# A change to a kernel

A Trainium2 kernel in raw Bass. Each change is traced through the code before it is run; then its result is given, and at the end why.

## The inputs

From the reference program:

~~~python
kernel_name = 'mk_recurrent_d2_jaxref_r4_3d0aa8'
~~~

The reference program's inputs, by name, type and shape:

~~~text
L0_attn_x: float32 [4, 2048, 256]
L0_attn_Ws: float32 [16, 256]
L0_attn_bs: float32 [16]
L0_attn_Wi: float32 [16, 256]
L0_attn_bi: float32 [16]
L0_attn_Wo: float32 [256, 16]
L0_attn_bo: float32 [256]
L0_attn_Wg: float32 [256, 256]
L0_attn_bg: float32 [256]
L0_attn_ln_w: float32 [256]
L0_attn_ln_b: float32 [256]
L0_attn_A: float32 [16, 16]
L0_ffn_Win: float32 [256, 64]
L0_ffn_bin_: float32 [64]
L0_ffn_W1: float32 [64, 16]
L0_ffn_b1: float32 [64, 16]
L0_ffn_W2: float32 [64, 16]
L0_ffn_b2: float32 [64]
L0_ffn_Wout: float32 [64, 256]
L0_ffn_bout: float32 [256]
L1_attn_Wq: float32 [256, 256]
L1_attn_bq: float32 [256]
L1_attn_Wk: float32 [256, 256]
L1_attn_bk: float32 [256]
L1_attn_Wv: float32 [256, 256]
L1_attn_bv: float32 [256]
L1_ffn_wg: float32 [256, 8]
L1_ffn_w1: float32 [8, 256, 1024]
L1_ffn_b1: float32 [8, 1024]
L1_ffn_w2: float32 [8, 1024, 256]
L1_ffn_b2: float32 [8, 256]
~~~

## The kernel

This version passes the check below. Parts that the changes do not touch are left out, as marked.

~~~python
from contextlib import ExitStack
import concourse.bass as bass
from concourse import mybir
P = 128
B, S, D = 4, 2048, 256
KD = D // P
N = B * S
NT = S // P
M, INNER = 64, 16
NR = INNER // 2
NS = 16
GRP = 32
L = 16
SWEEPS = 3
NCH = S // L
CPT = P // L
BANK = 512
H, DK = 16, 16
E, TOPK = 8, 2
HID = 1024
HT = HID // P
CAP = TOPK * N // E
# ... lines 23 to 25 left out
EPS = 1e-5
FIRST = 4
# ... lines 28 to 36 left out
I32 = mybir.dt.int32
# ... lines 38 to 41 left out
AX = mybir.AxisListType
# ... lines 43 to 74 left out
def laid_out(a):
    import numpy as np
    def rows(w):
        return w.reshape(KD, P, -1).transpose(1, 0, 2).reshape(P, -1)
# ... lines 79 to 82 left out
    first = np.zeros((P, W_ALL), np.float32)
# ... lines 84 to 95 left out
    for at, name in ((W_W1, "L0_ffn_W1"), (W_B1, "L0_ffn_b1"), (W_W2, "L0_ffn_W2")):
# ... lines 97 to 101 left out
        first[r, W_BS] = a["L0_attn_bs"]
        first[r, W_BI] = a["L0_attn_bi"]
# ... lines 104 to 114 left out
def program(nc, args):
    v = Shared()
    v.consts, v.x, v.first_w, v.raw_w, v.late_w, v.ew1, v.ew2, v.eb2, v.out = args
    v.xn3_dram = nc.dram_tensor("xn3_rows", [N, D + E], F32, kind="Internal").ap()
    v.y_dram = nc.dram_tensor("expert_sums", [N + CAP, D], F32, kind="Internal").ap()
    stack = ExitStack()
    with stack:
        def sb(name, shape, dt=F32, at=stack):
            return at.enter_context(nc.sbuf_tensor(name, shape, dt))
        v.sem = lambda name: stack.enter_context(nc.semaphore(name))
        v.x_first = v.sem("x_first")
        v.x_in = v.sem("x_in")
        v.cst = sb("cst", [P, C_ALL])
        v.ident = v.cst[:, C_ID:C_ID + P]
        v.ones = v.cst[:, C_ONE:C_ONE + P]
        v.iota = v.cst[:, C_IOTA:C_IOTA + P]
        v.prod_st = sb("prod_st", [P, NT, B * D])
        v.x_st = sb("x_st", [P, NT, B * D])
        v.logit_st = sb("logit_st", [P, B, NT, E])
        v.b1t = sb("b1t", [P, (E + 1) * HT])
        v.late_in = v.sem("late_in")
        front = stack.enter_context(ExitStack())
        late = sb("late", [P, L_B1], at=front)
# ... lines 138 to 141 left out
        v.wo_pad = late[:, L_WO:L_WO + B * D].rearrange("p (b d) -> p b d", b=B)
        v.at_blk = late[:, L_AT:L_AT + P]
        v.h_st = sb("h_st", [P, L, NCH], at=front)
        early = stack.enter_context(ExitStack())
        first = sb("first", [P, W_ALL], at=early)
        v.first = first
        v.wu = first[:, W_WU:W_WU + KD * P].rearrange("p (k n) -> p k n", k=KD)
        v.wgate = first[:, W_WG:W_WG + KD * D].rearrange("p (k d) -> p k d", k=KD)
        v.win2 = first[:, W_WIN:W_WIN + KD * P].rearrange("p (k m) -> p k m", k=KD)
        v.woa = first[:, W_WOA:W_WOA + D]
        v.bgate = first[:, W_BG:W_BG + D]
        v.w1c = first[:, W_W1:W_W1 + NR]
        v.u_bias = sb("u_bias", [P, 1], at=early)
        v.bb = sb("bb", [P, NR], at=early)
        v.nbb = sb("nbb", [P, NR], at=early)
        v.dsum = sb("dsum", [P, NR, M], at=early)
        v.gconst = sb("gconst", [P, 1], at=early)
# ... lines 159 to 164 stand in the diff
        early.close()
        attend(nc, v)
        front.close()
        with ExitStack() as back:
            v.idx = sb("idx", [P, E * CAP // P + 2 * BLK], I32, at=back)
            v.dst = sb("dst", [P, E * CAP // P + 2 * BLK], I32, at=back)
            v.raw = sb("raw", [P, 2, KD * HID], at=back)
# ... lines 172 to 176 left out
def prepare(nc, v):
    ident, cst = v.ident, v.cst
    with ExitStack() as c:
        def sb(name, shape, dt=F32):
            return c.enter_context(nc.sbuf_tensor(name, shape, dt))
        def psum(name, shape):
            return c.enter_context(nc.psum_tensor(name, shape, F32))
        sem = v.sem
# ... lines 185 to 195 left out
        first = v.first
# ... lines 197 to 207 left out
        u_done = sem("p_u_done")
        g_done = sem("p_g_done")
        k_done = sem("p_k_done")
        bout_step = sem("p_bout_step")
        with nc.Block() as block:
            @block.sync
            def _(sp):
                sp.dma_start(cst[:, :], v.consts).then_inc(cst_in, 16)
# ... lines 216 to 231 stand in the diff
                pool.memset(v.bout3[:, :], 0.0).then_inc(bout_step, 1)
                pool.wait_ge(raw_in, 16)
                pool.tensor_copy(part3[:, 0, :], bout).then_inc(bout_step, 1)
                for n in range(1, 3):
                    pool.wait_ge(bout_step, 2 * n)
                    pool.tensor_tensor(bout, bout, part3[:, n - 1, :], ALU.subtract).then_inc(bout_step, 1)
# ... lines 238 to 243 left out
            def _(pe):
                pe.wait_ge(first_in, 16)
                pe.wait_ge(lnb_ready, 1)
                for k in range(KD):
                    last = pe.matmul(pg[:, 0:D], lnb_b[:, k, :], v.wgate[:, k, :], start=(k == 0), stop=(k == KD - 1))
                last.then_inc(g_done, 1)
                pe.wait_ge(raw_sum, 1)
                for k in range(KD):
                    last = pe.matmul(pu[:, 0:1], wi[:, k, :], lnb[:, k:k + 1], start=(k == 0), stop=(k == KD - 1))
                last.then_inc(u_done, 1)
                pe.wait_ge(wbs_ready, 1)
                pe.matmul(pk[0:M, 0:1], sel[:, :], wbs[:, :], start=True, stop=True).then_inc(k_done, 1)
            @block.vector
            def _(dve):
                link = sem("p_link")
                done = [0]
                def linked(ins):
                    done[0] += 1
                    ins.then_inc(link, 1)
# ... lines 263 to 270 left out
                dve.tensor_tensor(wi, wi, v.wu, ALU.add).then_inc(raw_sum, 1)
# ... lines 272 to 277 left out
                dve.tensor_reduce(wbs[:, :], wb[:, :], AX.X, ALU.add).then_inc(wbs_ready, 1)
# ... lines 279 to 282 left out
                dve.tensor_tensor(v.bgate, v.bgate, pg[:, 0:D], ALU.add)
                for k in range(KD):
                    dve.tensor_scalar(v.wgate[:, k, :], v.wgate[:, k, :], lnw[:, k:k + 1], None, ALU.mult)
                dve.wait_ge(u_done, 1)
                linked(dve.scalar_tensor_tensor(v.u_bias[:, :], pu[:, 0:1], first[:, W_BS:W_BS + 1],
                                                first[:, W_BI:W_BI + 1], ALU.add, ALU.add))
# ... lines 289 to 303 stand in the diff
            body(i, u, 4)
    for i in (NT // 2 - 2, NT // 2 - 1):
        for u in range(2):
# ... lines 307 to 312 stand in the diff
        def psum(name, shape):
# ... lines 314 to 354 stand in the diff
        low_ready = sem("a_low_ready")
        high_ready = sem("a_high_ready")
        kan_done = sem("a_kan_done")
        gT_ready = sem("a_gT_ready")
# ... lines 359 to 523 stand in the diff
                        pe.wait_ge(high_ready, HALF * t + r + 1)
# ... lines 525 to 598 stand in the diff
                pe.nop()
            @block.scalar
            def _(act):
                def sweep(n):
                    for l in range(L):
# ... lines 604 to 631 stand in the diff
    PAIR0 = [0, 4, 7, 9]
    PV = 2 * B - 1
    with ExitStack() as c:
        def sb(name, shape, dt=F32):
            return c.enter_context(nc.sbuf_tensor(name, shape, dt))
        def psum(name, shape):
            return c.enter_context(nc.psum_tensor(name, shape, F32))
        sem = v.sem
        hs = [sb(f"c_hs{n}", [P, CPT, L]) for n in range(2)]
        xn = [sb(f"c_xn{n}", [P, B, D]) for n in range(2)]
        xnT = sb("c_xnT", [P, KD, BANK])
# ... lines 643 to 651 left out
        st = sb("c_st", [P, B, 6])
        mv = sb("c_mv", [P, B, 2])
        ta = sb("c_ta", [P, B])
        r1 = sb("c_r1", [P, B])
        mhalf = sb("c_mhalf", [P, B])
        eps = sb("c_eps", [P, B])
# ... lines 658 to 661 left out
        pT = psum("c_pT", [P, KD, BANK])
# ... lines 663 to 665 left out
        passed = sem("c_passed")
        open_ = sem("c_open")
# ... lines 668 to 674 left out
        stats = sem("c_stats")
        rchain = sem("c_rchain")
        r_ready = sem("c_r_ready")
        xn_ready = sem("c_xn_ready")
        xn_out = [sem(f"c_xn_out{n}") for n in range(2)]
        t_done = sem("c_t_done")
        t_evac = sem("c_t_evac")
# ... lines 682 to 684 left out
        q_done = sem("c_q_done")
# ... lines 686 to 700 left out
        with nc.Block() as block:
            @block.sync
            def _(sp):
                for s in xn_out:
                    sp.sem_inc(s, 16)
                rows = v.xn3_dram.rearrange("(b t p) d -> t p b d", b=B, p=P)
                with sp.Fori(0, NT // 2) as i:
                    for u in range(2):
                        t = 2 * i + u
                        sp.wait_ge(xn_ready, t + 1)
                        sp.dma_start(rows[t][:, :, 0:D], xn[u][:, :, :]).then_inc(xn_out[u], 16)
                for u in range(2):
                    sp.wait_ge(xn_out[u], 16 * NT // 2 + 16)
                sp.wait_ge(lg_out, 16 * NT)
            @block.gpsimd
            def _(pool):
                pool.sem_inc(pv_step, PV + 1)
                for n, (t, value) in enumerate(((mhalf[:, :], -0.5), (eps[:, :], EPS))):
                    pool.memset(t, value).then_inc(open_, 1)
                    pool.wait_ge(open_, n + 1)
                def scale(t):
                    pool.wait_ge(stats, t + 1)
                    pool.tensor_tensor(ta[:, :], mv[:, :, 1], eps[:, :], ALU.add).then_inc(rchain, 1)
                    pool.wait_ge(rchain, t + 1)
                    pool.tensor_tensor(r1[:, :], ta[:, :], mhalf[:, :], ALU.pow).then_inc(r_ready, 1)
                for t in range(3):
                    scale(t)
                def body(i, u, left):
# ... lines 729 to 731 left out
                    for j in range(B):
# ... lines 733 to 737 left out
                        if n:
                            pool.wait_ge(pv_step, steps_through(t - 1) + n)
                            pool.sem_inc(passed, 1)
# ... lines 741 to 743 left out
                        if j:
                            pool.wait_ge(pv_step, steps_through(t - 1) + n)
                            pool.sem_inc(passed, 1)
                            pool.tensor_tensor(o, o, part, ALU.add).then_inc(pv_step, 1)
# ... lines 748 to 752 left out
            def _(dve):
                dve.memset(sc[:, :, :, :], -1e30).then_inc(masked, 1)
                def layer0(t):
                    dve.wait_ge(o_done, t + 1)
                    dve.tensor_tensor(v.prod_st[:, t, :], pX[:, :, :].rearrange("p b d -> p (b d)"),
                                      v.prod_st[:, t, :], ALU.mult).then_inc(op_ready, 1)
                    dve.wait_ge(op_ready, t + 1)
                    dve.tensor_tensor(v.x_st[:, t, :], v.prod_st[:, t, :], v.x_st[:, t, :], ALU.add).then_inc(x1_ready, 1)
                    dve.wait_ge(x1_ready, t + 1)
                    dve.sem_inc(passed, 1)
# ... lines 763 to 766 left out
                    dve.sem_inc(passed, 1)
                    for b in range(B):
                        last = dve.bn_aggr(mv[:, b, :], st[:, b, :])
                    last.then_inc(stats, 1)
                def normalise(t, u, stores):
                    dve.wait_ge(r_ready, t + 1)
                    dve.wait_ge(xn_out[u], 16 * stores + 16)
                    for b in range(B):
                        last = dve.tensor_scalar(xn[u][:, b, :], v.x_st[:, t, b * D:(b + 1) * D],
                                                 mv[:, b, 0:1], r1[:, b:b + 1], ALU.subtract, ALU.mult)
                    last.then_inc(xn_ready, 1)
# ... lines 778 to 783 left out
                for n in range(1, 3):
                    dve.wait_ge(bias_ready, 2 * n - 1)
                    dve.tensor_tensor(rest[:, :], flat if n == 1 else rest[:, :], part3[:, n - 1, :],
                                      ALU.subtract).then_inc(bias_ready, 1)
# ... lines 788 to 838 left out
            def _(act):
# ... lines 840 to 847 left out
                rows = v.xn3_dram.rearrange("(b t p) d -> t p b d", b=B, p=P)
# ... lines 849 to 889 left out
            def _(pe):
# ... lines 891 to 898 left out
                def turn(t, u):
                    pe.wait_ge(xn_ready, t + 1)
                    for kk in range(KD):
                        for b in range(B):
                            last = pe.transpose(pT[:, kk, b * P:(b + 1) * P], xn[u][:, b, kk * P:(kk + 1) * P], ident)
                    last.then_inc(t_done, 1)
# ... lines 905 to 909 left out
                def body(i, u, left):
                    t = 2 * i + u
                    pe.wait_ge(t_evac, t + 1)
                    for n, (dst, done) in enumerate(((pY, q_done), (pX, k_done), (pY, v_done))):
# ... lines 914 to 928 left out
                        for b in range(B):
                            for kk in range(KD):
                                last = pe.matmul(dst[:, b, :], xnT[:, kk, b * P:(b + 1) * P],
                                                 v.wqkv[:, kk, n * D:(n + 1) * D], start=False, stop=(kk == KD - 1),
                                                 skip_group_check=True)
# ... lines 934 to 940 left out
def route(nc, v):
    K2 = TOPK * NG
    NB = 8
    INNER_N = 4
    with ExitStack() as c:
        def sb(name, shape, dt=F32):
            return c.enter_context(nc.sbuf_tensor(name, shape, dt))
        sem = v.sem
# ... lines 949 to 952 left out
        first = sb("d_first", [P, TOPK, NG])
        total = sb("d_total", [P, E, K2])
        within = sb("d_within", [P, E, K2])
        before = sb("d_before", [P, E, K2])
# ... lines 957 to 959 left out
        slot = sb("d_slot", [P, K2])
# ... lines 961 to 993 left out
        counted = iota[:, :, :].unsqueeze(1).broadcast_to([P, NB // INNER_N, P, INNER_N])
        with nc.Block() as block:
            @block.sync
            def _(sp):
                sp.dma_start(v.raw[:, 0, :].rearrange("p (k h) -> p k h", k=KD),
                             v.ew1[0].rearrange("(k p) h -> p k h", p=P)).then_inc(v.w1_in, 16)
                sp.dma_start(v.raw[:, 1, :].rearrange("p (t d) -> p t d", t=HT),
                             v.ew2[0].rearrange("(t p) d -> p t d", p=P)).then_inc(v.w2_in, 16)
# ... lines 1002 to 1090 left out
        def sb(name, shape, dt=F32):
            return c.enter_context(nc.sbuf_tensor(name, shape, dt))
        def psum(name, shape):
            return c.enter_context(nc.psum_tensor(name, shape, F32))
        sem = v.sem
# ... lines 1096 to 1107 left out
        scale = [sb(f"e_scale{n}", [P, 3], I32) for n in range(2)]
# ... lines 1109 to 1124 left out
        pT = psum("e_pT", [P, KD, BANK])
# ... lines 1126 to 1128 left out
        passed = sem("e_passed")
# ... lines 1130 to 1139 left out
        step = sem("e_step")
        scales_ready = sem("e_scales_ready")
        icols = sem("e_icols")
        x_in = [sem(f"e_x_in{n}") for n in range(2)]
        t_done = sem("e_t_done")
# ... lines 1145 to 1158 left out
        STEPS = 8
# ... lines 1160 to 1389 left out
                def turn(u, uses):
                    pe.wait_ge(x_in[u], 16 * BLK * uses)
                    for k in range(KD):
                        for q in range(BLK):
                            last = pe.transpose(pT[:, k, q * P:(q + 1) * P], xg[u][:, q, k * P:(k + 1) * P], v.ident)
                    last.then_inc(t_done, 1)
# ... lines 1396 to 1445 left out
def combine(nc, v):
    with ExitStack() as c:
        def sb(name, shape, dt=F32):
            return c.enter_context(nc.sbuf_tensor(name, shape, dt))
        sem = v.sem
        NB = 8
# ... lines 1452 to 1454 left out
        passed = sem("f_passed")
# ... lines 1456 to 1476 left out
                def body(i, n, left):
                    t = NB * i + n
                    sp.wait_ge(o_ready, t + 1)
                    sp.dma_start(dst[t], ya[n][:, :].rearrange("p (b d) -> p b d", b=B)).then_inc(o_out[n], 16)
                    if left >= AHEAD:
                        m = (n + AHEAD) % NB
                        sp.wait_ge(o_out[m], 16 * (i + (n + AHEAD) // NB) + 16)
                        load(t + AHEAD, m)
# ... lines 1485 to 1488 left out
            def _(act):
                def body(i, n, left):
                    act.wait_ge(y_in[n], 16 * (i + 1))
                    act.sem_inc(passed, 1)
                    act.activation(ya[n][:, :], ya[n][:, :], ACT.Silu).then_inc(silu_ready, 1)
                rounds(act, body)
            @block.vector
            def _(dve):
                def body(i, n, left):
                    t = NB * i + n
                    dve.wait_ge(silu_ready, t + 1)
                    dve.tensor_tensor(ya[n][:, :], ya[n][:, :], v.prod_st[:, t, :], ALU.mult).then_inc(sg_ready, 1)
                rounds(dve, body)
            @block.gpsimd
            def _(pool):
                def body(i, n, left):
                    t = NB * i + n
                    pool.wait_ge(sg_ready, t + 1)
                    pool.sem_inc(passed, 1)
                    pool.tensor_tensor(ya[n][:, :], ya[n][:, :], v.x_st[:, t, :], ALU.add).then_inc(o_ready, 1)
                rounds(pool, body)
# ... lines 1510 to 1515 left out
    first, raw, late = laid_out(host)
# ... lines 1517 to 1525 left out
~~~

## The check

Each version is built for the chip and then run in the instruction-level simulator with its race detector on. The run must end, and the outputs must be finite and agree with the reference within bounds. A version can fail by a data race, a semaphore race, a deadlock, NaN or inf, wrong values, a read of memory that it has not written, or a refusal by the build. The simulator fills memory that was never written with NaN and refuses most reads of bytes that still belong to an earlier tile.

## Change 1, to the kernel above

~~~diff
--- before.py
+++ after.py
@@ -159,6 +159,8 @@
         v.bout3 = sb("bout3", [P, D], BF16, at=early)
         v.one3 = sb("one3", [P, P], BF16, at=early)
         v.u_st = sb("u_st", [P, L, NCH], at=early)
+        v.flag = sb("flag", [1, 1], I32, at=early)
+        v.state, v.summed, v.flagged = v.sem("r_state"), v.sem("r_summed"), v.sem("r_flagged")
         prepare(nc, v)
         mix(nc, v)
         recur(nc, v)
@@ -216,16 +218,17 @@
                 for b in range(B):
                     sp.dma_start(v.x_st[:, 0:FIRST, b * D:(b + 1) * D],
                                  v.x[b, 0:FIRST * P, :].rearrange("(t p) d -> p t d", p=P)).then_inc(v.x_first, 16)
+                for n in range(1, NT // FIRST):
+                    for b in range(B):
+                        rows = v.x[b, n * FIRST * P:(n + 1) * FIRST * P, :]
+                        sp.dma_start(v.x_st[:, n * FIRST:(n + 1) * FIRST, b * D:(b + 1) * D],
+                                     rows.rearrange("(t p) d -> p t d", p=P)).then_inc(v.x_in, 16)
                 sp.dma_start(v.late[:, :], v.late_w[:, 0:L_B1]).then_inc(v.late_in, 16)
                 sp.dma_start(v.b1t[:, :], v.late_w[:, L_B1:L_ALL]).then_inc(v.late_in, 16)
             @block.scalar
             def _(act):
                 act.dma_start(first[:, :], v.first_w).then_inc(first_in, 16)
                 act.dma_start(raw[:, :], v.raw_w).then_inc(raw_in, 16)
-                act.wait_ge(v.x_first, 16 * B)
-                for b in range(B):
-                    act.dma_start(v.x_st[:, FIRST:, b * D:(b + 1) * D],
-                                  v.x[b, FIRST * P:, :].rearrange("(t p) d -> p t d", p=P)).then_inc(v.x_in, 16)
             @block.gpsimd
             def _(pool):
                 pool.memset(v.one3[:, :], 1.0)
@@ -289,15 +292,6 @@
                 linked(dve.tensor_tensor(v.u_bias[:, :], v.u_bias[:, :], cst[:, C_SAT:C_SAT + 1], ALU.add))
                 dve.wait_ge(k_done, 1)
                 linked(dve.tensor_tensor(v.gconst[0:M, :], pk[0:M, 0:1], first[0:M, W_B2:W_B2 + 1], ALU.add))
-def pairs(eng, body, first=0):
-    for i in range(first):
-        for u in range(2):
-            body(i, u, True, True)
-    with eng.Fori(first, NT // 2 - 1) as i:
-        for u in range(2):
-            body(i, u, True, True)
-    for u in range(2):
-        body(NT // 2 - 1, u, u == 0, False)
 def tiles(eng, body):
     with eng.Fori(0, NT // 2 - 2) as i:
         for u in range(2):
@@ -307,6 +301,7 @@
             body(i, u, NT - 1 - 2 * i - u)
 def mix(nc, v):
     ident = v.ident
+    SLOTS = 4
     with ExitStack() as c:
         def sb(name, shape, dt=F32):
             return c.enter_context(nc.sbuf_tensor(name, shape, dt))
@@ -314,41 +309,55 @@
             return c.enter_context(nc.psum_tensor(name, shape, F32))
         sem = v.sem
         HALF = NR // 2
+        PAIR = 2
         xn = [sb(f"a_xn{n}", [P, B, D]) for n in range(2)]
-        xnT = sb("a_xnT", [P, KD, BANK])
         low = [sb(f"a_low{n}", [P, BANK]) for n in range(HALF)]
         s2 = sb("a_s2", [P, BANK])
         ag = sb("a_ag", [P, P])
         high = [*(sb(f"a_high{n}", [P, BANK]) for n in range(HALF - 1)), s2]
         gT = sb("a_gT", [P, BANK])
         sf = sb("a_sf", [P, B * D])
-        st = sb("a_st", [P, B, 6])
-        mv = sb("a_mv", [P, B, 2])
-        r1 = sb("a_r1", [P, B])
-        again = [sb(f"a_again{n}", [P, B]) for n in range(2)]
-        ta = sb("a_ta", [P, B])
-        mhalf = sb("a_mhalf", [P, B])
-        eps = sb("a_eps", [P, B])
+        st = [sb(f"a_st{n}", [P, B, 6]) for n in range(2)]
+        mv = sb("a_mv", [P, NT, B, 2])
+        r1 = sb("a_r1", [P, NT, B])
+        nmr = sb("a_nmr", [P, NT, B])
+        again = sb("a_again", [P, NT, B])
+        ta = sb("a_ta", [P, PAIR, B])
+        tb = sb("a_tb", [P, PAIR, B])
+        mhalf = sb("a_mhalf", [P, PAIR, B])
+        mone = sb("a_mone", [P, PAIR, B])
+        eps = sb("a_eps", [P, PAIR, B])
+        zero = sb("a_zero", [P, D])
+        ends = sb("r_ends", [P, NCH])
+        diff = sb("r_diff", [P, NCH])
+        differs = sb("r_differs", [P, 1])
         pT = psum("a_pT", [P, KD, BANK])
         pS = psum("a_pS", [P, BANK])
         pGU = psum("a_pGU", [P, BANK])
         pG = psum("a_pG", [P, B, D])
         pZ = psum("a_pZ", [P, B, D])
+        turned = [pT[:, :, :].rearrange("p k c -> p (k c)"), pG[:, :, :].rearrange("p b d -> p (b d)")]
+        pU = [pS, pGU]
+        pR = [pT[:, n, 0:NCH] for n in range(2)]
         passed = sem("a_passed")
         open_ = sem("a_open")
+        cleared = sem("a_cleared")
+        zeroed = sem("a_zeroed")
         bn = sem("a_bn")
         stats = sem("a_stats")
         rchain = sem("a_rchain")
         r_ready = sem("a_r_ready")
+        nmr_ready = sem("a_nmr_ready")
+        first_xn = sem("a_first_xn")
         xn_ready = sem("a_xn_ready")
         again_ready = sem("a_again_ready")
         t_done = sem("a_t_done")
         t_evac = sem("a_t_evac")
+        u_done = sem("a_u_done")
+        ag_ready = sem("a_ag_ready")
+        u_evac = sem("a_u_evac")
         s_done = sem("a_s_done")
         s2_ready = sem("a_s2_ready")
-        u_done = sem("a_u_done")
-        u_evac = sem("a_u_evac")
-        ag_ready = sem("a_ag_ready")
         g_done = sem("a_g_done")
         y_ready = sem("a_y_ready")
         thy_ready = sem("a_thy_ready")
@@ -359,165 +368,261 @@
         z_done = sem("a_z_done")
         sf_ready = sem("a_sf_ready")
         p_done = sem("a_p_done")
+        again_xn = sem("a_again_xn")
         xs_ready = sem("a_xs_ready")
-        q_done = sem("a_q_done")
+        x_done = sem("a_x_done")
+        halved = sem("a_halved")
+        saved = sem("r_saved")
+        compared = sem("r_compared")
+        counted = sem("r_counted")
+        state, summed, flagged = v.state, v.summed, v.flagged
+        def xnT(t):
+            return v.prod_st[:, t, :].rearrange("p (k c) -> p k c", k=KD)
+        def steps_at(t, slot):
+            j = SLOTS * t + slot
+            return [(j, j // L, j % L)] if j < SWEEPS * L else []
         with nc.Block() as block:
             @block.sync
             def _(sp):
-                sp.wait_ge(v.late_in, 32)
+                sp.wait_ge(cleared, 1)
+                sp.wait_ge(t_evac, NT)
+                parts = (N + CAP) // (P * 8)
+                for n in range(parts):
+                    rows = slice(n * P * 8, (n + 1) * P * 8)
+                    sp.dma_start(v.y_dram[rows, :].rearrange("(p r) d -> p r d", p=P),
+                                 zero[:, :].unsqueeze(1).broadcast_to([P, 8, D])).then_inc(zeroed, 16)
+                sp.wait_ge(zeroed, 16 * parts)
             @block.gpsimd
             def _(pool):
-                for n, (t, value) in enumerate(((mhalf[:, :], -0.5), (eps[:, :], EPS))):
-                    pool.memset(t, value).then_inc(open_, 1)
+                for n, (t, value) in enumerate(((mhalf, -0.5), (mone, -1.0), (eps, EPS))):
+                    pool.memset(t[:, :, :], value).then_inc(open_, 1)
                     pool.wait_ge(open_, n + 1)
-                def scales(t, u):
-                    pool.wait_ge(stats, t + 1)
-                    pool.tensor_tensor(ta[:, :], mv[:, :, 1], eps[:, :], ALU.add).then_inc(rchain, 1)
-                    pool.wait_ge(rchain, 4 * t + 1)
-                    pool.tensor_tensor(r1[:, :], ta[:, :], mhalf[:, :], ALU.pow).then_inc(r_ready, 1)
-                    pool.wait_ge(r_ready, t + 1)
-                    pool.tensor_tensor(ta[:, :], mv[:, :, 1], r1[:, :], ALU.mult).then_inc(rchain, 1)
-                    pool.wait_ge(rchain, 4 * t + 2)
-                    pool.tensor_tensor(ta[:, :], ta[:, :], r1[:, :], ALU.mult).then_inc(rchain, 1)
-                    pool.wait_ge(rchain, 4 * t + 3)
-                    pool.tensor_tensor(ta[:, :], ta[:, :], eps[:, :], ALU.add).then_inc(rchain, 1)
-                    pool.wait_ge(rchain, 4 * t + 4)
-                    pool.tensor_tensor(again[u][:, :], ta[:, :], mhalf[:, :], ALU.pow).then_inc(again_ready, 1)
-                scales(0, 0)
-                def body(i, u, more, two_more):
-                    if more:
-                        scales(2 * i + u + 1, 1 - u)
-                pairs(pool, body)
+                for k in range(NT // PAIR):
+                    ts = slice(PAIR * k, PAIR * k + PAIR)
+                    pool.wait_ge(stats, PAIR * (k + 1))
+                    pool.tensor_tensor(ta[:, :, :], mv[:, ts, :, 1], eps[:, :, :], ALU.add).then_inc(rchain, 1)
+                    pool.tensor_tensor(tb[:, :, :], mv[:, ts, :, 0], mone[:, :, :], ALU.mult).then_inc(rchain, 1)
+                    pool.wait_ge(rchain, 5 * k + 2)
+                    pool.tensor_tensor(r1[:, ts, :], ta[:, :, :], mhalf[:, :, :], ALU.pow).then_inc(r_ready, 1)
+                    pool.wait_ge(r_ready, k + 1)
+                    pool.tensor_tensor(nmr[:, ts, :], tb[:, :, :], r1[:, ts, :], ALU.mult).then_inc(nmr_ready, 1)
+                    pool.tensor_tensor(ta[:, :, :], mv[:, ts, :, 1], r1[:, ts, :], ALU.mult).then_inc(rchain, 1)
+                    pool.wait_ge(rchain, 5 * k + 3)
+                    pool.wait_ge(nmr_ready, k + 1)
+                    pool.tensor_tensor(ta[:, :, :], ta[:, :, :], r1[:, ts, :], ALU.mult).then_inc(rchain, 1)
+                    pool.wait_ge(rchain, 5 * k + 4)
+                    pool.tensor_tensor(ta[:, :, :], ta[:, :, :], eps[:, :, :], ALU.add).then_inc(rchain, 1)
+                    pool.wait_ge(rchain, 5 * k + 5)
+                    pool.tensor_tensor(again[:, ts, :], ta[:, :, :], mhalf[:, :, :], ALU.pow).then_inc(again_ready, 1)
+                    pool.wait_ge(again_ready, k + 1)
+                pool.memset(zero[:, :], 0.0).then_inc(cleared, 1)
             @block.vector
             def _(dve):
-                for s in (p_done, y_ready):
-                    dve.sem_inc(s, 1)
-                def measure(t, reused=True):
+                def measure(t):
+                    if t == 0:
+                        dve.wait_ge(v.x_first, 16 * B)
+                    elif t % FIRST == 0:
+                        dve.wait_ge(v.x_in, 16 * B * (t // FIRST))
                     for b in range(B):
-                        last = dve.bn_stats(st[:, b, :], v.x_st[:, t, b * D:(b + 1) * D])
+                        last = dve.bn_stats(st[t % 2][:, b, :], v.x_st[:, t, b * D:(b + 1) * D])
                     last.then_inc(bn, 1)
                     dve.wait_ge(bn, t + 1)
-                    if reused:
-                        dve.wait_ge(again_ready, t)
-                    dve.sem_inc(passed, 1)
                     for b in range(B):
-                        last = dve.bn_aggr(mv[:, b, :], st[:, b, :])
+                        last = dve.bn_aggr(mv[:, t, b, :], st[t % 2][:, b, :])
                     last.then_inc(stats, 1)
-                def normalise(t, u, reused=True):
-                    dve.wait_ge(r_ready, t + 1)
-                    if reused:
-                        dve.wait_ge(q_done, t - 1)
+                def first_rows(t):
+                    dve.wait_ge(r_ready, t // PAIR + 1)
+                    if t >= 2:
+                        dve.wait_ge(t_done, t - 1)
+                    dve.tensor_scalar(xn[t % 2][:, 0, :], v.x_st[:, t, 0:D], mv[:, t, 0, 0:1], r1[:, t, 0:1],
+                                      ALU.subtract, ALU.mult).then_inc(first_xn, 1)
+                def take_u(t):
+                    src = pU[t % 2]
+                    dve.wait_ge(u_done, t + 1)
+                    if t:
+                        dve.wait_ge(u_evac, t)
+                    dve.tensor_copy(ag[:, :], src[:, P:2 * P]).then_inc(ag_ready, 1)
+                    dve.wait_ge(ag_ready, t + 1)
+                    dve.tensor_tensor(v.u_st[:, :, t * CPT:(t + 1) * CPT].rearrange("p l c -> p c l"),
+                                      src[:, 0:P].rearrange("p (c l) -> p c l", l=L),
+                                      ag[:, :].rearrange("p (c l) -> p c l", l=L), ALU.mult).then_inc(u_evac, 1)
+                for t in range(PAIR):
+                    measure(t)
+                for t in range(NT):
+                    if t + PAIR < NT:
+                        measure(t + PAIR)
+                    first_rows(t)
+                    if t:
+                        take_u(t - 1)
+                take_u(NT - 1)
+                def normalise(t):
                     for b in range(B):
-                        last = dve.tensor_scalar(xn[u][:, b, :], v.x_st[:, t, b * D:(b + 1) * D],
-                                                 mv[:, b, 0:1], r1[:, b:b + 1], ALU.subtract, ALU.mult)
-                    last.then_inc(xn_ready, 1)
-                def finish(t, u):
-                    dve.wait_ge(sf_ready, t + 1 + 1)
-                    xf = xn[u][:, :, :].rearrange("p b d -> p (b d)")
-                    dve.tensor_tensor(xf, xf, sf[:, :], ALU.mult).then_inc(xs_ready, 1)
-                    dve.wait_ge(thy_ready, t + 1)
-                    dve.sem_inc(passed, 1)
-                    dve.scalar_tensor_tensor(v.prod_st[:, t, :], v.prod_st[:, t, :], 1.0,
-                                             sf[:, :], ALU.add, ALU.mult).then_inc(p_done, 1)
-                    dve.wait_ge(xs_ready, t + 1)
-                    dve.sem_inc(passed, 1)
-                    dve.tensor_tensor(v.x_st[:, t, :], v.x_st[:, t, :], xf, ALU.add).then_inc(q_done, 1)
-                dve.wait_ge(v.x_first, 16 * B)
-                measure(0, reused=False)
-                normalise(0, 0, reused=False)
-                def body(i, u, more, two_more):
-                    t = 2 * i + u
-                    first = isinstance(i, int) and t == 0
-                    if isinstance(i, int) and t + 1 == FIRST:
-                        dve.wait_ge(v.x_in, 16 * B)
-                    if more:
-                        measure(t + 1)
+                        last = dve.tensor_scalar(xn[t % 2][:, b, :], v.x_st[:, t, b * D:(b + 1) * D],
+                                                 mv[:, t, b, 0:1], r1[:, t, b:b + 1], ALU.subtract, ALU.mult)
+                    last.then_inc(again_xn, 1)
+                def units(t):
                     dve.wait_ge(s2_ready, t + 1)
                     for n in range(HALF):
                         r = HALF + n
                         dve.tensor_scalar(high[n][:, :], s2[:, :], v.w1c[:, r:r + 1], v.nbb[:, r:r + 1],
                                           ALU.mult, ALU.max).then_inc(high_ready, 1)
-                    dve.wait_ge(u_done, t + 1)
-                    dve.tensor_copy(ag[:, :], pGU[:, P:2 * P]).then_inc(ag_ready, 1)
-                    dve.wait_ge(ag_ready, t + 1)
-                    dve.tensor_tensor(v.u_st[:, :, bass.ts(t, CPT)].rearrange("p l c -> p c l"),
-                                      pGU[:, 0:P].rearrange("p (c l) -> p c l", l=L),
-                                      ag[:, :].rearrange("p (c l) -> p c l", l=L), ALU.mult).then_inc(u_evac, 1)
-                    if not first:
-                        finish(t - 1, 1 - u)
-                    if more:
-                        normalise(t + 1, 1 - u, reused=not first)
+                def finish(t):
+                    xf = xn[t % 2][:, :, :].rearrange("p b d -> p (b d)")
+                    dve.wait_ge(sf_ready, t + 1)
+                    dve.wait_ge(again_xn, t + 1)
+                    dve.tensor_tensor(xf, xf, sf[:, :], ALU.mult).then_inc(xs_ready, 1)
+                    dve.wait_ge(thy_ready, t + 1)
+                    dve.scalar_tensor_tensor(v.prod_st[:, t, :], v.prod_st[:, t, :], 1.0,
+                                             sf[:, :], ALU.add, ALU.mult).then_inc(p_done, 1)
+                    dve.wait_ge(xs_ready, t + 1)
+                    dve.tensor_tensor(v.x_st[:, t, :], v.x_st[:, t, :], xf, ALU.add).then_inc(x_done, 1)
+                dve.wait_ge(t_done, NT)
+                normalise(0)
+                units(0)
+                for t in range(NT):
                     dve.wait_ge(g_done, t + 1)
-                    dve.sem_inc(passed, 1)
                     for b in range(B):
                         last = dve.scalar_tensor_tensor(v.prod_st[:, t, b * D:(b + 1) * D], pG[:, b, :],
-                                                        again[u][:, b:b + 1], v.bgate, ALU.mult, ALU.add)
+                                                        again[:, t, b:b + 1], v.bgate, ALU.mult, ALU.add)
                     last.then_inc(y_ready, 1)
-                pairs(dve, body, first=FIRST // 2)
-                finish(NT - 1, 1)
+                    if t:
+                        finish(t - 1)
+                    if t + 1 < NT:
+                        if t:
+                            dve.wait_ge(x_done, t)
+                        normalise(t + 1)
+                        units(t + 1)
+                    if t == 2:
+                        dve.wait_ge(v.late_in, 32)
+                        dve.tensor_scalar(v.wo_pad, v.wo_pad, 0.5, None, ALU.mult).then_inc(halved, 1)
+                    elif t == 9:
+                        dve.wait_ge(state, L * (SWEEPS - 1))
+                        dve.tensor_copy(ends[:, :], v.h_st[:, L - 1, :]).then_inc(saved, 1)
+                    elif t == 13:
+                        dve.wait_ge(saved, 1)
+                        dve.wait_ge(state, L * SWEEPS)
+                        dve.tensor_tensor(diff[:, :], v.h_st[:, L - 1, :], ends[:, :], ALU.not_equal).then_inc(compared, 1)
+                        dve.wait_ge(compared, 1)
+                        dve.tensor_reduce(differs[:, :], diff[:, :], AX.X, ALU.max).then_inc(compared, 1)
+                    elif t == NT - 1:
+                        dve.wait_ge(counted, 1)
+                        dve.tensor_copy(v.flag[0:1, 0:1], pT[0:1, 0, 0:1]).then_inc(flagged, 1)
+                finish(NT - 1)
             @block.scalar
             def _(act):
                 act.preload_act_table_set("silu_and_others")
-                for s in (gT_ready, sf_ready):
-                    act.sem_inc(s, 1)
-                def evac(t):
+                def rows(t):
+                    act.wait_ge(nmr_ready, t // PAIR + 1)
+                    if t >= 2:
+                        act.wait_ge(t_done, t - 1)
+                    for b in range(1, B):
+                        last = act.activation(xn[t % 2][:, b, :], v.x_st[:, t, b * D:(b + 1) * D], ACT.Identity,
+                                              scale=r1[:, t, b:b + 1], bias=nmr[:, t, b:b + 1])
+                    last.then_inc(xn_ready, 1)
+                def take_turned(t):
                     act.wait_ge(t_done, t + 1)
-                    act.activation(xnT[:, :, :], pT[:, :, :], ACT.Copy).then_inc(t_evac, 1)
-                evac(0)
-                def body(i, u, more, two_more):
-                    t = 2 * i + u
+                    act.activation(v.prod_st[:, t, :], turned[t % 2], ACT.Copy).then_inc(t_evac, 1)
+                for t in range(NT):
+                    rows(t)
+                    if t:
+                        take_turned(t - 1)
+                take_turned(NT - 1)
+                def take_s(t):
                     act.wait_ge(s_done, t + 1)
-                    act.sem_inc(passed, 1)
                     act.activation(s2[:, :], pS[:, :], ACT.Copy).then_inc(s2_ready, 1)
+                def units(t):
                     for r in range(HALF):
                         act.activation(low[r][:, :], pS[:, :], ACT.Relu, bias=v.bb[:, r:r + 1],
                                        scale=v.w1c[:, r:r + 1]).then_inc(low_ready, 1)
+                def step(t, slot):
+                    for j, n, l in steps_at(t, slot):
+                        act.wait_ge(summed, j + 1)
+                        if j == SWEEPS * L - 1:
+                            act.wait_ge(saved, 1)
+                        act.activation(v.h_st[:, l, :], pR[j % 2], ACT.Tanh, bias=v.u_bias[:, 0:1]).then_inc(state, 1)
+                take_s(0)
+                units(0)
+                for t in range(NT):
+                    step(t, 0)
+                    act.wait_ge(y_ready, t + 1)
+                    act.activation(v.prod_st[:, t, :], v.prod_st[:, t, :], ACT.Tanh, scale=0.5).then_inc(thy_ready, 1)
                     act.wait_ge(kan_done, t + 1)
+                    act.activation(gT[:, :], pGU[:, :], ACT.Identity, bias=v.gconst[:, 0:1]).then_inc(gT_ready, 1)
+                    step(t, 1)
+                    if t + 1 < NT:
+                        take_s(t + 1)
+                    step(t, 2)
+                    if t + 1 < NT:
+                        units(t + 1)
                     act.wait_ge(z_done, t + 1)
-                    act.activation(gT[:, :], pGU[:, :], ACT.Identity, bias=v.gconst[:, 0:1]).then_inc(gT_ready, 1)
-                    if more:
-                        evac(t + 1)
-                    act.wait_ge(y_ready, t + 1 + 1)
-                    act.sem_inc(passed, 1)
-                    act.activation(v.prod_st[:, t, :], v.prod_st[:, t, :], ACT.Tanh, scale=0.5).then_inc(thy_ready, 1)
-                    act.wait_ge(z_done, t + 1 + 1)
-                    act.wait_ge(p_done, t + 1)
+                    if t:
+                        act.wait_ge(p_done, t)
                     act.activation(sf[:, :], pZ[:, :, :].rearrange("p b d -> p (b d)"), ACT.Silu).then_inc(sf_ready, 1)
-                pairs(act, body)
+                    step(t, 3)
             @block.tensor
             def _(pe):
-                pe.sem_inc(z_done, 1)
-                def turn(t, u):
+                def turn(t):
+                    dst = turned[t % 2]
+                    pe.wait_ge(first_xn, t + 1)
                     pe.wait_ge(xn_ready, t + 1)
+                    if t >= 2:
+                        pe.wait_ge(t_evac, t - 1)
                     for k in range(KD):
                         for b in range(B):
-                            last = pe.transpose(pT[:, k, b * P:(b + 1) * P], xn[u][:, b, k * P:(k + 1) * P], ident)
+                            at = k * BANK + b * P
+                            last = pe.transpose(dst[:, at:at + P], xn[t % 2][:, b, k * P:(k + 1) * P], ident)
                     last.then_inc(t_done, 1)
-                turn(0, 0)
-                def body(i, u, more, two_more):
-                    t = 2 * i + u
+                def recurrence_input(t):
+                    dst = pU[t % 2]
                     pe.wait_ge(t_evac, t + 1)
-                    for k in range(KD):
-                        last = pe.matmul(pS[:, :], v.win2[:, k, :], xnT[:, k, :], start=(k == 0), stop=(k == KD - 1))
-                    last.then_inc(s_done, 1)
-                    pe.wait_ge(gT_ready, t + 1)
-                    pe.wait_ge(again_ready, t + 1)
+                    pe.wait_ge(again_ready, t // PAIR + 1)
+                    if t >= 2:
+                        pe.wait_ge(u_evac, t - 1)
                     for b in range(B):
-                        pe.matmul(pGU[GRP * b:GRP * b + GRP, P:2 * P], again[u][:, b:b + 1].broadcast_to([P, GRP]), ident,
+                        pe.matmul(dst[GRP * b:GRP * b + GRP, P:2 * P], again[:, t, b:b + 1].broadcast_to([P, GRP]), ident,
                                   start=True, stop=True)
                     for k in range(KD):
                         for b in range(B):
                             r = slice(GRP * b, GRP * b + GRP)
-                            last = pe.matmul(pGU[r, 0:P], v.wu[:, k, r], xnT[:, k, b * P:(b + 1) * P],
+                            last = pe.matmul(dst[r, 0:P], v.wu[:, k, r], xnT(t)[:, k, b * P:(b + 1) * P],
                                              start=(k == 0), stop=(k == KD - 1))
                     last.then_inc(u_done, 1)
-                    pe.wait_ge(y_ready, t + 1)
+                for t in range(NT):
+                    turn(t)
+                    if t:
+                        recurrence_input(t - 1)
+                recurrence_input(NT - 1)
+                def inner(t):
+                    for k in range(KD):
+                        last = pe.matmul(pS[:, :], v.win2[:, k, :], xnT(t)[:, k, :], start=(k == 0), stop=(k == KD - 1))
+                    last.then_inc(s_done, 1)
+                def step(t, slot):
+                    for j, n, l in steps_at(t, slot):
+                        if j:
+                            pe.wait_ge(state, j)
+                        ins = pe.matmul(pR[j % 2], ident, v.u_st[:, l, :], start=True, stop=(j == 0),
+                                        skip_group_check=True)
+                        if l:
+                            ins = pe.matmul(pR[j % 2], v.at_blk, v.h_st[:, l - 1, :], start=False, stop=True,
+                                            skip_group_check=True)
+                        elif n:
+                            ins = pe.matmul(pR[j % 2][:, 1:NCH], v.at_blk, v.h_st[:, L - 1, 0:NCH - 1],
+                                            start=False, stop=True, skip_group_check=True)
+                        ins.then_inc(summed, 1)
+                pe.wait_ge(u_evac, NT)
+                pe.wait_ge(v.late_in, 32)
+                inner(0)
+                for t in range(NT):
+                    if t:
+                        pe.wait_ge(y_ready, t)
                     for b in range(B):
                         for k in range(KD):
-                            last = pe.matmul(pG[:, b, :], xnT[:, k, b * P:(b + 1) * P], v.wgate[:, k, :],
+                            last = pe.matmul(pG[:, b, :], xnT(t)[:, k, b * P:(b + 1) * P], v.wgate[:, k, :],
                                              start=(k == 0), stop=(k == KD - 1))
                     last.then_inc(g_done, 1)
-                    pe.wait_ge(u_evac, t + 1)
+                    step(t, 0)
+                    if t:
+                        pe.wait_ge(gT_ready, t)
                     for r in range(HALF):
                         pe.wait_ge(low_ready, HALF * t + r + 1)
                         pe.matmul(pGU[0:M, :], v.dsum[:, r, :], low[r][:, :], start=(r == 0), stop=(r == HALF - 1))
@@ -525,74 +630,48 @@
                         last = pe.matmul(pGU[M:2 * M, :], v.dsum[:, HALF + r, :], high[r][:, :],
                                          start=(r == 0), stop=(r == HALF - 1))
                     last.then_inc(kan_done, 1)
-                    if more:
-                        turn(t + 1, 1 - u)
-                    pe.wait_ge(sf_ready, t + 1)
+                    step(t, 1)
+                    if t + 1 < NT:
+                        inner(t + 1)
+                    step(t, 2)
+                    if t:
+                        pe.wait_ge(sf_ready, t)
                     for n in range(2):
                         pe.matmul(pZ[:, 2 * n:2 * n + 2, :], v.one3[:, :],
                                   v.bout3[:, :].unsqueeze(1).broadcast_to([P, 2, D]),
                                   start=True, stop=False, skip_group_check=True)
-                    pe.wait_ge(gT_ready, t + 1 + 1)
+                    pe.wait_ge(gT_ready, t + 1)
                     for b in range(B):
                         last = pe.matmul(pZ[:, b, :], gT[:, b * P:(b + 1) * P], v.woa, start=False, stop=True,
                                          skip_group_check=True)
                     last.then_inc(z_done, 1)
-                pairs(pe, body)
+                    step(t, 3)
+                    if t == NT - 2:
+                        pe.wait_ge(compared, 2)
+                        pe.matmul(pT[0:1, 0, 0:1], differs[:, :], v.ones[:, 0:1], start=True, stop=True).then_inc(counted, 1)
 def recur(nc, v):
     with ExitStack() as c:
-        sem = v.sem
-        ends = c.enter_context(nc.sbuf_tensor("r_ends", [P, NCH], F32))
-        diff = c.enter_context(nc.sbuf_tensor("r_diff", [P, NCH], F32))
-        differs = c.enter_context(nc.sbuf_tensor("r_differs", [P, 1], F32))
-        flag = c.enter_context(nc.sbuf_tensor("r_flag", [1, 1], I32))
         pr = c.enter_context(nc.psum_tensor("r_p", [P, L, NCH], F32))
-        pf = c.enter_context(nc.psum_tensor("r_pf", [P, BANK], F32))
         STEPS = BANK // NCH
-        summed = sem("r_summed")
-        state = sem("r_state")
-        saved = sem("r_saved")
-        compared = sem("r_compared")
-        counted = sem("r_counted")
-        flagged = sem("r_flagged")
-        zero = c.enter_context(nc.sbuf_tensor("r_zero", [P, 8 * D], F32))
-        cleared = sem("r_cleared")
-        zeroed = sem("r_zeroed")
+        state, summed, flagged = v.state, v.summed, v.flagged
         with nc.Block() as block:
-            @block.gpsimd
-            def _(pool):
-                pool.memset(zero[:, :], 0.0).then_inc(cleared, 1)
-            @block.sync
-            def _(sp):
-                sp.wait_ge(cleared, 1)
-                parts = (N + CAP) // (P * 8)
-                for n in range(parts):
-                    rows = slice(n * P * 8, (n + 1) * P * 8)
-                    sp.dma_start(v.y_dram[rows, :].rearrange("(p r) d -> p (r d)", p=P), zero[:, :]).then_inc(zeroed, 16)
-                sp.wait_ge(zeroed, 16 * parts)
             @block.tensor
             def _(pe):
-                def sweep(n, first=False):
+                def sweep(n):
                     pe.wait_ge(state, L * n)
                     for q in range(L // STEPS):
-                        ins = pe.matmul(pr[:, q * STEPS:(q + 1) * STEPS, :].rearrange("p l c -> p (l c)"), v.ident,
-                                        v.u_st[:, q * STEPS:(q + 1) * STEPS, :].rearrange("p l c -> p (l c)"),
-                                        start=True, stop=False, skip_group_check=True)
-                        if q == 0 and first:
-                            ins.then_inc(summed, 1)
-                        elif q == 0:
+                        pe.matmul(pr[:, q * STEPS:(q + 1) * STEPS, :].rearrange("p l c -> p (l c)"), v.ident,
+                                  v.u_st[:, q * STEPS:(q + 1) * STEPS, :].rearrange("p l c -> p (l c)"),
+                                  start=True, stop=False, skip_group_check=True)
+                        if q == 0:
                             pe.matmul(pr[:, 0, 1:NCH], v.at_blk, v.h_st[:, L - 1, 0:NCH - 1],
                                       start=False, stop=True, skip_group_check=True).then_inc(summed, 1)
                     for l in range(1, L):
                         pe.wait_ge(state, L * n + l)
                         pe.matmul(pr[:, l, :], v.at_blk, v.h_st[:, l - 1, :],
                                   start=False, stop=True, skip_group_check=True).then_inc(summed, 1)
-                sweep(0, first=True)
-                for n in range(1, SWEEPS):
-                    sweep(n)
-                pe.wait_ge(compared, 2)
-                pe.matmul(pf[0:1, 0:1], differs[:, :], v.ones[:, 0:1], start=True, stop=True).then_inc(counted, 1)
                 pe.wait_ge(flagged, 1)
-                again = pe.value_load(flag[0:1, 0:1], min_val=0, max_val=P)
+                again = pe.value_load(v.flag[0:1, 0:1], min_val=0, max_val=P)
                 with pe.If(again > 0):
                     with pe.Fori(SWEEPS, NCH + 1) as n:
                         sweep(n)
@@ -604,28 +683,12 @@
                         act.wait_ge(summed, L * n + l + 1)
                         act.activation(v.h_st[:, l, :], pr[:, l, :], ACT.Tanh,
                                        bias=v.u_bias[:, 0:1]).then_inc(state, 1)
-                for n in range(SWEEPS - 1):
-                    sweep(n)
-                act.wait_ge(saved, 1)
-                sweep(SWEEPS - 1)
                 act.wait_ge(flagged, 1)
-                again = act.value_load(flag[0:1, 0:1], min_val=0, max_val=P)
+                again = act.value_load(v.flag[0:1, 0:1], min_val=0, max_val=P)
                 with act.If(again > 0):
                     with act.Fori(SWEEPS, NCH + 1) as n:
                         sweep(n)
                 act.nop()
-            @block.vector
-            def _(dve):
-                dve.tensor_scalar(v.wo_pad, v.wo_pad, 0.5, None, ALU.mult)
-                dve.wait_ge(state, L * (SWEEPS - 1))
-                dve.tensor_copy(ends[:, :], v.h_st[:, L - 1, :]).then_inc(saved, 1)
-                dve.wait_ge(saved, 1)
-                dve.wait_ge(state, L * SWEEPS)
-                dve.tensor_tensor(diff[:, :], v.h_st[:, L - 1, :], ends[:, :], ALU.not_equal).then_inc(compared, 1)
-                dve.wait_ge(compared, 1)
-                dve.tensor_reduce(differs[:, :], diff[:, :], AX.X, ALU.max).then_inc(compared, 1)
-                dve.wait_ge(counted, 1)
-                dve.tensor_copy(flag[0:1, 0:1], pf[0:1, 0:1]).then_inc(flagged, 1)
 def attend(nc, v):
     ident = v.ident
     NP = B * (B + 1) // 2
~~~

### Trace

1. The hunks, in the diff's order.
 - Allocation: adds `v.flag` and hoists semaphores `r_state`, `r_summed`, `r_flagged`.
 - `prepare`: the loads of `x_st` tiles 4..15 move from the scalar queue (4 DMAs after a wait on `x_first`) to the sync queue. They become 12 DMAs, all incrementing `v.x_in`, with no wait before them.
 - `pairs` goes; the loops are unrolled in Python.
 - `mix` buffers: `a_xnT` goes and `prod_st[:, t, :]` holds the transposes. `mv`, `r1`, `again`, `nmr` become per tile. `turned` = pT/pG, `pU` = pS/pGU, `pR` = the two banks of pT.
 - `mix` bodies: a first pass over all tiles (statistics, transposes, recurrence input), then a second pass with the gate, the KAN units and 48 recurrence steps woven in. Sync zeroes `y_dram`.
 - `recur` keeps only the conditional extra sweeps.

2. PSUM space. pT has 2 banks, pS 1, pGU 1, pG 2 and pZ 2, which is 8 in all. The views add none. In `recur`, `pr` is 16*128*4 = 8 KiB, or 4 banks. SBUF: 4096 bytes of `a_xnT` go. `zero` 1024, `ends` and `diff` 512 each, and the small statistics total less than that. No space concern.

3. Pool chain. For k = 0: `stats` >= 2, then `ta` and `tb` bring `rchain` to 2. The wait `5 * k + 2` needs both. The following waits are 3, 4, 5. For k = 1 it starts at 5 and waits for 7; for k = 7 the last wait is 40. `ta` is rewritten after `r_ready`, and `tb` after `nmr_ready`. The shapes [P,2,4] agree. GpSimd touches SBUF only. Closed.

4. First pass, DVE and ACT. `measure(0)` and `measure(1)` precede the loop, so `r_ready` 1 can come. At t = 2, `measure(4)` runs before `first_rows(2)`, which needs `stats` 4, already given. Row 0 of `xn[t % 2]` comes from DVE, rows 1..3 from ACT, and `turn` waits for both `first_xn` and `xn_ready`. Reuse at t = 2 waits `t_done` 1, which is turn(0). ACT scale and bias are [P,1] operands, which the Trainium skill's ScalarE page allows. Closed by those waits.

5. First pass, PE. turn(2) into pT waits `t_evac` 1; turn(3) into pG waits 2. recurrence_input(2) into pS waits `u_evac` 1. ACT does rows(t), then take_turned(t-1); of the turns, rows(t) needs turn(t-2) only, so no cycle there. Last trip: recurrence_input(15) waits `t_evac` 16. The gate/transposed-time order over one bank and quadrant is kept, since each b of `dst[r, ...]` writes its own 32-partition quadrant, so its start flag clears only that quadrant.

6. Does the second pass reuse banks too early? `pe.wait_ge(u_evac, NT)` clears pS and pGU, and `t_evac` 16 clears pT and pG. inner(t+1) rewrites pS after `kan(t)` has waited on `low_ready` and `high_ready`; the latter implies `s2_ready`. kan(t) rewrites pGU after `gT_ready` t. pZ waits `sf_ready` t, pG waits `y_ready` t. Step j writes `pR[j % 2]` after `state` j. Closed.

7. Does `prod_st[t]` get overwritten while PE still reads the transposes? Readers are recurrence_input(t), inner(t) and the gate. The overwrite follows `g_done` t+1, and matmuls complete in program order. Tanh follows `y_ready`, and the finish follows `thy_ready`. s2 and low are rewritten after `kan_done`. `xn[0]` at normalise(2) waits `x_done` 1. Closed.

8. Is there a deadlock in the second pass? At trip t, PE's gate needs `y_ready` t from the previous DVE trip. ACT's step(t,0) needs PE's step(t,0), which follows the gate. kan(t) needs units(t), done in trip t-1 on DVE and ACT. finish(t-1) on DVE needs `sf_ready` t, from ACT's trip t-1, which needs `z_done` t and `p_done` t-1. units(t+1) on DVE needs take_s(t+1), which needs kan(t) and inner(t+1), both free of DVE's trip t end. j = 47 falls at t = 11, slot 3, and waits `saved`, made at DVE trip 9, where `state` 32 came at t = 7. `compared` 2 at DVE trip 13 precedes PE's wait at t = 14, and `counted` precedes DVE's trip 15. No cycle.

9. Recurrence and tail. n = 0, l = 0 has one matmul; n >= 1 adds `h_st[:, L - 1, 0:NCH - 1]`, as the old sweep did. `at_blk` follows `late_in` 32, the total of two DMAs. `wo_pad` is halved after the same wait. `v.flag` is written before `flagged`, and `recur` continues `state` at 48 = L * SWEEPS. `zeroed` waits 160 for 10 DMAs, the full total. Closed.

10. The `x_in` count. Producers: for n = 1..3 and b = 0..3, `.then_inc(v.x_in, 16)`, 12 DMAs, 192 in total, issued back to back. Consumers: `dve.wait_ge(v.x_in, 16 * B * (t // FIRST))`, so 64 at t = 4, 128 at t = 8, 192 at t = 12. Can 64 be reached without the four n = 1 loads complete?

11. Nothing waits between the groups on the sync queue, so all 12 can be in flight. The Trainium skill's DMA page says that completion is not FIFO per issuing engine. It also says that a wait on a semaphore shared by DMAs in flight can pass before the earlier one has landed, since later DMAs' engine completions fill the count. So increments of the n = 2 loads can help meet 64 while a share of `x_st[:, 4:8, ...]` is missing, and `measure(4)` would read it. Only the wait for 192 is exact. The old code had 4 DMAs on `x_in` and one wait for all 64, so this hazard is new.

12. Do other visible semaphores take partial counts from DMAs in flight together? `x_first` waits for its whole 64, `late_in` for 32, `zeroed` for 160. The kept code gives its rotating stores one semaphore per slot (`xn_out[n]`, `o_out[n]`). `x_in` stands alone.

13. Weighing. The two-pass pipeline closes in buffers, banks and waits. The one fault found is the waits for 64 and 128 on `v.x_in`, which different increments can meet. It comes early, at DVE's `measure(4)`, and a detector that treats DMA completions as unordered meets it on any schedule. If the simulator orders DMAs of one queue, the version would pass. The forecast is a semaphore race.

Verdict before the run: it fails with a semaphore race (chance of passing: 32 in 100).

### Result

The version failed with a semaphore race.

~~~text
SemaphoreRace: DVE (I-355) waits for semaphore $101 x_in >= 64, which can be met by SP (I-57) (incremented it to 16), SP (I-58) (incremented it to 32), SP (I-59) (incremented it to 48), SP (I-60) (incremented it to 64) and also by SP (I-65) (incremented it to 144), SP (I-66) (incremented it to 160), SP (I-67) (incremented it to 176), SP (I-68) (incremented it to 192): on hardware the wait may pass after either.
~~~

## Trying a fix

Steps 10 and 11 found it: `measure(4)` waits for `x_in >= 64`, meant for the n = 1 loads I-57 to I-60. The n = 3 loads I-65 to I-68 share the semaphore unordered; the wait for 128 has the same slip, so each group needs its own.

~~~diff
--- before.py
+++ after.py
@@ -124,5 +124,5 @@
         v.sem = lambda name: stack.enter_context(nc.semaphore(name))
         v.x_first = v.sem("x_first")
-        v.x_in = v.sem("x_in")
+        v.x_in = [v.sem(f"x_in{n}") for n in range(1, NT // FIRST)]
         v.cst = sb("cst", [P, C_ALL])
         v.ident = v.cst[:, C_ID:C_ID + P]
@@ -223,5 +223,5 @@
                         rows = v.x[b, n * FIRST * P:(n + 1) * FIRST * P, :]
                         sp.dma_start(v.x_st[:, n * FIRST:(n + 1) * FIRST, b * D:(b + 1) * D],
-                                     rows.rearrange("(t p) d -> p t d", p=P)).then_inc(v.x_in, 16)
+                                     rows.rearrange("(t p) d -> p t d", p=P)).then_inc(v.x_in[n - 1], 16)
                 sp.dma_start(v.late[:, :], v.late_w[:, 0:L_B1]).then_inc(v.late_in, 16)
                 sp.dma_start(v.b1t[:, :], v.late_w[:, L_B1:L_ALL]).then_inc(v.late_in, 16)
@@ -423,5 +423,5 @@
                         dve.wait_ge(v.x_first, 16 * B)
                     elif t % FIRST == 0:
-                        dve.wait_ge(v.x_in, 16 * B * (t // FIRST))
+                        dve.wait_ge(v.x_in[t // FIRST - 1], 16 * B)
                     for b in range(B):
                         last = dve.bn_stats(st[t % 2][:, b, :], v.x_st[:, t, b * D:(b + 1) * D])
~~~

Each of the three semaphores receives exactly four increments of 16, and `measure` at t = 4, 8 and 12 waits for that full 64, so no other load can stand in. All twelve loads stay queued without waits. Two more semaphores are taken, which likely fit. The remaining risks are a left-out use of `v.x_in` and a second fault in the long pipeline that this early race hid; the other visible waits close on recount. Chance of passing: 77 in 100.

The patched version passed the check.

The run confirms the cause and that three semaphores fit. The patch cures the fault: each group's wait needs its own full total, and the patch takes two more semaphores. The twelve loads still leave without waits between them. Separate semaphores are not the only cure: issuing each later group after a wait for the earlier groups' full count would also order its increments, but then the loads would not all be queued at once. No left-out line broke over `v.x_in` as a list. The patched version was not run on a chip.

## Why change 1 failed

The rule is in the Trainium skill's DMA page: completion is not FIFO per issuing engine, and DMAs in flight that share one semaphore can fill each other's count. Before the change every load on `x_in` was counted by one wait for the whole total, so no increment was left over. On a chip `bn_stats` could read a part of `x_st` not yet landed; the DMA page reports such stale reads on trn2.

The trace in hindsight. The forecast was right. Steps 10 and 11 decided it, and they hold. The message names the group that ends at 192, where step 11 spoke of the n = 2 loads; both can contribute to the 64. Recounted: `rchain` 5 per pair, 40 at k = 7; `zeroed` 160 for 10 DMAs; j = 47 at t = 11, slot 3; `state` 32 reached at t = 7. Step 13 left open that the simulator might order DMAs of one queue; the result settles that it does not count on such order here. The patched version keeps the pipeline that steps 3 to 9 closed, and it passes.

To carry over. When several DMAs share a semaphore, check every wait for less than its final total: an increment that the wait does not count can help meet it, unless that increment is ordered after the wait or after the increments that the wait counts. Issuing the DMAs from one queue does not give that order; a semaphore for each group makes it unnecessary.
